# A change to a kernel

A Trainium2 kernel in raw Bass. Each change is traced through the code before it is run; then its result is given, and at the end why.

## The inputs

The reference program's inputs, by name, type and shape:

~~~text
L0_attn_hidden_states: float32 [4, 512, 512]
L0_attn_w_q_down: float32 [512, 192]
L0_attn_w_q_up_nope: float32 [192, 4096]
L0_attn_w_q_up_rope: float32 [192, 2048]
L0_attn_w_kv_down: float32 [512, 64]
L0_attn_w_k_rope: float32 [512, 64]
L0_attn_w_uk: float32 [4096, 64]
L0_attn_w_uv: float32 [4096, 64]
L0_attn_w_out: float32 [4096, 512]
L0_ffn_W_base: float32 [512, 512]
L0_ffn_b_base: float32 [512]
L0_ffn_lora_A: float32 [16, 8, 512]
L0_ffn_lora_B: float32 [16, 512, 8]
L0_ffn_router_W: float32 [16, 512]
L0_ffn_router_b: float32 [16]
L0_ffn_domain_prior: float32 [16]
L0_ffn_active: int32 [4]
~~~

## The kernel

This version passes the check below. Parts that the changes do not touch are left out, as marked.

~~~python
from contextlib import ExitStack
import numpy as np
import concourse.bass as bass
from concourse import mybir
F32 = mybir.dt.float32
F32R = mybir.dt.float32r
BF16 = mybir.dt.bfloat16
I32 = mybir.dt.int32
ALU = mybir.AluOpType
ACT = mybir.ActivationFunctionType
AX = mybir.AxisListType.X
P = 128
NB, S, D = 4, 512, 512
ST = S // P
KC = D // P
H = 32
QL, KVL, DN, DR, DV = 192, 64, 128, 64, 128
HD = KVL + DR
HALF = DR // 2
NE, R = 4, 8
NZ = NE * R
# ... lines 22 to 27 left out
PAIRS = H // 2
STEPS = 3 * ST
FIRST, DOWN = ST, 2 * ST
OH = D // 2
W0 = OH + NZ + NE
WB = W0 + OH
DC = QL + KVL + DR
UNITS = 5
# ... lines 36 to 48 left out
HEAD_BLOCKS = 11
# ... lines 50 to 52 left out
TAIL = UNITS + 1
ACT_BANKS = (0, 2, 4)
# ... lines 55 to 64 stand in the diff
    wavelengths = f(2.0 * np.pi) / freqs
    ramp = np.clip((wavelengths / f(4096.0) - f(1.0)) / f(32.0 - 1.0), f(0.0), f(1.0))
    inv_freq = freqs / (f(1.0) - ramp + ramp * f(40.0))
    angle = np.arange(S, dtype=f)[:, None] * inv_freq[None, :]
    cos = np.cos(angle).astype(f).reshape(ST, P, HALF).transpose(1, 0, 2)
    sin = np.sin(angle).astype(f).reshape(ST, P, HALF).transpose(1, 0, 2)
    cosT = np.cos(angle).astype(f).T
# ... lines 72 to 80 stand in the diff
        sbuf_start = (nc.sbuf_base + 31) // 32 * 32
        sbuf_end = nc.sbuf_usable_end
        cursor = [sbuf_start]
        def place(name, shape, dt, at=None):
            size = int(np.prod(shape[1:])) * mybir.dt.size(dt)
            size = (size + 31) // 32 * 32
            where = cursor if at is None else at
            t = nc.alloc_sbuf_tensor_at(name, list(shape), dt, offset=where[0])
            where[0] += size
            assert where[0] <= sbuf_end, (name, where[0] - sbuf_end)
            return t
        wb_hi = place("wb_hi", [P, KC, WB], F32R)
        wb_lo = place("wb_lo", [P, KC, WB], F32R)
        lora_up = place("lora_up", [P, D], F32R)
        wd_hi = place("wd_hi", [P, KC, DC], F32R)
# ... lines 96 to 99 left out
        x_sb = place("x_sb", [P, ST, D], F32)
# ... lines 101 to 107 left out
        ident = place("ident", [P, P], F32)
# ... lines 109 to 119 left out
        warm_slot = small[0:1, 56:60]
        region_a = [cursor[0]]
# ... lines 122 to 138 stand in the diff
        zT_hi = [place(f"zT_hi{i}", [P, P], F32R, rb) for i in range(2)]
# ... lines 140 to 146 stand in the diff
        down_nat = place("down_nat", [P, KC, DC], F32, rb)
        active_sb = place("active_sb", [1, NE], I32, rb)
        gate_row = place("gate_row", [1, 2 * NE], F32, rb)
        prior_raw = place("prior_raw", [P, NE], F32, rb)
        bias_nat = place("bias_nat", [P, KC], F32, rb)
        after_staging = rb[0]
        rb = [region_b0]
# ... lines 154 to 164 left out
        uv_nat = [place(f"uv_nat{i}", [P, 2, KVL], F32, after_outputs) for i in range(SLOTS_OUT)]
        cosT = place("cosT", [P, S], F32, after_outputs)
        sinT = place("sinT", [P, S], F32, after_outputs)
        after_scores, turned_home = [after_outputs[0]], [after_outputs[0]]
        qT_hi = [place(f"qT_hi{i}", [P, 2, S], F32R, after_outputs) for i in range(2)]
# ... lines 170 to 176 stand in the diff
        Y = [ctx.enter_context(nc.psum_tensor(f"Y{i}", [P, 2, 512], F32)) for i in range(2)]
        XZ = [ctx.enter_context(nc.psum_tensor(f"XZ{i}", [P, 2, 512], F32)) for i in range(2)]
        X, Z = [xz[:, 0, :] for xz in XZ], [xz[:, 1, :] for xz in XZ]
# ... lines 180 to 186 stand in the diff
        last_out_ps = (Y[0][:, 1, :], Y[1][:, 0, :], Y[1][:, 1, :], Y[0][:, 0, :])
        def f32(t):
            return t.bitcast(F32)
        active_in, x_in = sem("active_in"), [sem(f"x_in{t}") for t in range(ST)]
        tables_in, ffn_in, lora_in, gate_in = sem("tables_in"), sem("ffn_in"), sem("lora_in"), sem("gate_in")
        down_in, rope_in, uk_in = sem("down_in"), sem("rope_in"), sem("uk_in")
        nope_in = [sem(f"nope_in{i}") for i in range(2)]
# ... lines 194 to 207 stand in the diff
        G4 = H // 4
        FOLDS_FIRST = (8,)
# ... lines 210 to 220 left out
        zT_ps, zT_hi_set, zT_lo_set = sem("zT_ps"), sem("zT_hi_set"), sem("zT_lo_set")
        y_done, x_updated, z_static = sem("y_done"), sem("x_updated"), sem("z_static")
        x_out = [sem(f"x_out{t}") for t in range(ST)]
        down_ps, down_set, k_cos_set, k_rot_set = sem("down_ps"), sem("down_set"), sem("k_cos_set"), sem("k_rot_set")
        ckT_ps, ckT_hi, ckT_lo = sem("ckT_ps"), sem("ckT_hi"), sem("ckT_lo")
# ... lines 226 to 230 left out
        q_done, q_rot_set, q_sum_set = sem("q_done"), sem("q_rot_set"), sem("q_sum_set")
        qT_hi_set, qT_lo_set = sem("qT_hi_set"), sem("qT_lo_set")
# ... lines 233 to 273 left out
        def probT_unit(v):
# ... lines 275 to 277 left out
            at = HEAD_BLOCKS * (k % 2) + k // 2
# ... lines 279 to 283 left out
        def copy_probT(eng, do, b, g, v):
            pair = 16 * b + BODY_PAIRS * g + v // UNITS
            eng.wait_ge(probT_done, 80 * b + BODY * g + v + 1)
            if known(g, v, UNITS):
                eng.wait_ge(pv_done, pair)
            if eng.engine == nc.scalar.engine:
                do.activation(probT_unit(v), bank_unit(v), ACT.Copy).then_inc(probT_by_act, 1)
# ... lines 291 to 297 stand in the diff
        LAST_PAIR = PAIRS - 1
        with nc.Block() as block:
            @block.sync
            def _(sp):
                def store(b, t, last):
                    sp.wait_ge(x_updated, 8 * b + 4 + (0 if last else ST) + t + 1)
                    sp.dma_start(out[bass.ds(b, 1), t * P:(t + 1) * P, :].rearrange("a p d -> (a p) d"),
                                 x_sb[:, t, :]).then_inc(x_out[t], 16)
                def move(b, t):
                    sp.wait_ge(x_out[t], 16 * (b + 1))
                    sp.dma_start(x_sb[:, t, :], x_next[t][:]).then_inc(x_moved[t // 2], 16)
                def sequence(b):
                    sp.wait_ge(scores_ps, SLOTS * (b + 1))
                    for t in range(ST):
                        sp.dma_start(x_next[t][:], hidden[bass.ds(b + 1, 1), t * P:(t + 1) * P, :]
                                     .rearrange("a p d -> (a p) d")).then_inc(x_in[t], 16)
# ... lines 314 to 320 left out
                def load_out(r):
                    for j in range(SLOTS_OUT):
# ... lines 323 to 333 stand in the diff
                        sp.dma_start(rope_bb[64 * j:64 * j + 64, :, :],
# ... lines 335 to 342 stand in the diff
                        a = sp.value_load(active_sb[0:1, e:e + 1], min_val=0, max_val=lora_A.shape[0] - 1)
                        chosen.append(a)
                        sp.dma_start(lora_nat[e * R:(e + 1) * R, :],
# ... lines 346 to 369 stand in the diff
                    for j in range(2):
                        sp.dma_start(cosT[64 + 32 * j:96 + 32 * j, :], rope_cosT).then_inc(turns_in, 16)
# ... lines 372 to 376 left out
                for i in range(2):
                    sp.wait_ge(x_moved[i], 32 * (NB - 1) + 1)
                for t in range(ST):
                    sp.wait_ge(x_out[t], 16 * NB)
            @block.gpsimd
            def _(pool):
# ... lines 383 to 396 left out
                def down_deviations(b, s):
                    d, at = 4 * b + s - DOWN, slice(s, s + 1)
# ... lines 399 to 418 left out
                def qT_low(m, head, par, cols=slice(0, S)):
                    pool.wait_ge(qT_hi_set, m + 1)
                    nc.gpsimd.tensor_tensor(qT_lo[par][:, head, cols], q_sums[par][:, head, cols],
                                            f32(qT_hi[par][:, head, cols]), ALU.subtract).then_inc(qT_lo_set, 1)
                def first_queries(b):
                    pool.wait_ge(down_shift_set, 4 * (b + 1))
                    m = q_index(b + 1, 0, 0)
                    for head in range(2):
                        q_sum(m + head, head, 0)
                        qT_low(m + head, head, 0)
                        if head == 0:
                            pool.wait_ge(qT_lo_set, m + 1)
                def opening_queries():
                    for j, (head, cols) in enumerate(FIRST_PARTS):
                        if j:
                            before, where = FIRST_PARTS[j - 1]
                            qT_low(j - 1, before, 0, where)
                            pool.wait_ge(qT_lo_set, j)
                        q_sum(j, head, 0, cols)
                    qT_low(3, 1, 0, LATE)
                def opening():
                    pool.memset(ident[:], 0.0).then_inc(ident_set, 1)
                    pool.memset(mask[:], 0.0).then_inc(ident_set, 1)
                    pool.memset(up_nat[:], 0.0).then_inc(up_zeroed, 1)
# ... lines 443 to 449 left out
                    pool.wait_ge(ident_set, 2)
                    pool.affine_select(out=ident[:], in_=ident[:], compare_op=ALU.not_equal, fill=1.0, base=0,
                                       pattern=[[-1, P]], channel_multiplier=1).then_inc(ident_set, 1)
# ... lines 453 to 455 left out
                    pool.wait_ge(ident_set, 3)
# ... lines 457 to 515 left out
            def _(pe):
# ... lines 517 to 555 left out
                def transpose_z(b, s):
                    pe.wait_ge(za_set, ffn_tile_of(b, s) + 1)
                    nc.tensor.transpose(Z[0][:, 0:P], za[ffn_of(b, s) % 2][:].rearrange("p a z -> p (a z)"),
                                        ident[:]).then_inc(zT_ps, 1)
                def lora(b, s):
                    f = ffn_tile_of(b, s)
                    pe.wait_ge(zT_hi_set, f + 1)
                    pe.wait_ge(zT_lo_set, f + 1)
# ... lines 564 to 569 left out
                def transpose_down(b, s):
                    d = 4 * (b + 1) + s - DOWN
                    pe.wait_ge(down_set, d + 1)
                    pe.wait_ge(k_rot_set, d + 1)
# ... lines 574 to 593 stand in the diff
                    last.then_inc(loraT_ps, 1)
                    pe.wait_ge(up_filled, 1)
# ... lines 596 to 625 stand in the diff
                    j = i % SLOTS_OUT
                    pe.wait_ge(out_in[j], 32 * (i // SLOTS_OUT + 1))
                    if i in (0, 1):
                        pe.wait_ge(x_updated, ST)
                    elif i < PAIRS // 2:
# ... lines 631 to 636 stand in the diff
                                                wout_nat[j][:, h, :], start=True, stop=True, tile_position=(0, 64 * h))
                    last.then_inc(outw_ps, 1)
# ... lines 639 to 641 left out
                    nc.tensor.matmul(gate_ps, cosT[0:1, 0:P], gate_row[:], start=True, stop=True).then_inc(gate_spread, 1)
# ... lines 643 to 661 stand in the diff
                        pe.wait_ge(xT_hi_set, s - FIRST + 1)
# ... lines 663 to 672 left out
                        ffn_products(-1, s, 0, transposes)
# ... lines 674 to 697 stand in the diff
                    pe.wait_ge(down_hi_set, 1)
                    pe.wait_ge(down_lo_set, 1)
                    pe.wait_ge(fold_hi, G4)
                    pe.wait_ge(fold_lo, G4)
                    pe.wait_ge(x_updated, ST)
                    for s in range(DOWN, STEPS):
                        if s == DOWN + 1:
                            pe.wait_ge(outw_lo, PAIRS // 2)
                        elif s >= DOWN + 2:
                            pe.wait_ge(ckT_hi, s - DOWN - 1)
                            pe.wait_ge(ckT_lo, s - DOWN - 1)
# ... lines 709 to 724 left out
                def steps(b, order):
                    for i, s in enumerate(order):
# ... lines 727 to 741 left out
                        if i == MIXED - 2:
                            pe.wait_ge(ckT_hi, 4 * (b + 2))
                            pe.wait_ge(ckT_lo, 4 * (b + 2))
# ... lines 745 to 752 left out
                def q_products(m, n, head, bank, cols=slice(0, S)):
                    hi, lo, rest = (w[:, 2 * n + head, :]
                                    for w in (wq1_hi, wq1_lo, wq2))
                    parts = ((hi, cq_hi[:, 0, cols]), (lo, cq_hi[:, 0, cols]), (hi, cq_lo[:, 0, cols]),
                             (rest, cq_hi[:, 1, cols]), (rest, cq_lo[:, 1, cols]))
                    for j, (w, c) in enumerate(parts):
                        last = nc.tensor.matmul(bank[:, cols], w, c, start=(j == 0), stop=(j == 4))
# ... lines 760 to 766 stand in the diff
                    par = (u // UNITS) % 2
                    members = [(c, (i + 1) * P, qT_hi[par][:, h, i * P:(i + 1) * P], qT_lo[par][:, h, i * P:(i + 1) * P])
                               for h, i, c in MEMBERS[u % UNITS]]
                    bank = score_ps[u % 2]
# ... lines 771 to 778 left out
                def transpose_probs(b, g, v):
# ... lines 780 to 786 left out
                    for h, i, c in MEMBERS[v % UNITS]:
                        for j in range(i + 1):
                            at = slice(c + j * P, c + (j + 1) * P)
# ... lines 790 to 820 left out
                def output_products(two, buffer, t, k, bank):
                    rows = slice((ST - 1 - t) * P, (ST - t) * P)
# ... lines 823 to 870 left out
            def _(act):
# ... lines 872 to 875 left out
                def z_high(b, s):
                    act.wait_ge(zT_ps, ffn_tile_of(b, s) + 1)
                    nc.scalar.activation(zT_hi[ffn_of(b, s) % 2][:], Z[0][:, 0:P], ACT.Copy).then_inc(zT_hi_set, 1)
# ... lines 879 to 882 left out
                def down_copies(b, s):
                    t, d = s - DOWN, 4 * (b + 1) + s - DOWN
                    act.wait_ge(k_cos_set, d + 1)
                    flat, bank = down[s % 2][:].rearrange("p a r -> p (a r)"), banks_of(b, s)[:, 0, :]
                    nc.scalar.activation(flat[:, 0:QL], bank[:, 0:QL], ACT.Copy)
                    nc.scalar.activation(flat[:, QL:2 * P + KVL], bank[:, P:QL + KVL], ACT.Copy)
                    nc.scalar.activation(ckv[:, t, :], bank[:, QL:QL + KVL], ACT.Copy).then_inc(down_set, 1)
                def ckT_high(b, s):
                    bank = banks_of(b, s)[:, 1, :]
                    rows = slice((s - DOWN) * P, (s - DOWN + 1) * P)
                    act.wait_ge(ckT_ps, 4 * (b + 1) + s - DOWN + 1)
# ... lines 894 to 917 stand in the diff
                    nc.scalar.activation(wo_hi[:, i, :], outw_bank(i), ACT.Copy).then_inc(outw_hi, 1)
                def opening_queries():
                    ckT_high(-1, STEPS - 1)
# ... lines 921 to 939 stand in the diff
                    act.wait_ge(upT_ps, 1)
                    nc.scalar.activation(lora_up[:], weights_ps[0], ACT.Copy).then_inc(up_hi, 1)
# ... lines 942 to 944 left out
                    for s in range(FIRST, DOWN):
# ... lines 946 to 948 left out
                            xT_high(-1, s + 1)
# ... lines 950 to 965 stand in the diff
                        output_hi(i)
                    for s in range(DOWN, STEPS):
                        if s > DOWN:
                            ckT_high(-1, s - 1)
                        if s + 1 < STEPS:
# ... lines 971 to 1059 left out
            def _(dve):
# ... lines 1061 to 1097 left out
                def gate_rows(b, s):
                    f, bank, nth = ffn_tile_of(b, s), banks_of(b, s), ffn_of(b, s) - (FIRST if first(b + 1) else 0)
# ... lines 1100 to 1120 left out
                def update_rows(b, s):
                    dve.wait_ge(y_done, ffn_tile_of(b, s) + 1)
                    x = x_tile(b, s).rearrange("p (a o) -> p a o", a=2)
                    nc.vector.scalar_tensor_tensor(out=x, in0=banks_of(b, s)[:, :, 0:OH], scalar=0.5, in1=x,
                                                   op0=ALU.mult, op1=ALU.add).then_inc(x_updated, 1)
# ... lines 1126 to 1136 left out
                def ckT_low(b, s):
                    bank = banks_of(b, s)[:, 1, :]
                    rows = slice((s - DOWN) * P, (s - DOWN + 1) * P)
                    dve.wait_ge(ckT_hi, 4 * (b + 1) + s - DOWN + 1)
                    nc.vector.tensor_tensor(cq_lo[:, 0, rows], bank[:, 0:P], f32(cq_hi[:, 0, rows]), ALU.subtract)
                    nc.vector.tensor_tensor(cq_lo[0:64, 1, rows], bank[0:64, P:2 * P], f32(cq_hi[0:64, 1, rows]),
                                            ALU.subtract)
# ... lines 1144 to 1155 stand in the diff
                    for j in range(2):
# ... lines 1157 to 1169 stand in the diff
                                            bank[64:P, 256:512].rearrange("p (h r) -> p h r", h=4),
                                            f32(wq2[64:P, heads, 0:KVL]), ALU.subtract).then_inc(fold_lo, 1)
                def down_norms(part):
                    if part < 2:
                        for s in (DOWN + 2 * part, DOWN + 2 * part + 1):
                            dve.wait_ge(x_updated, s - DOWN + 1)
                            row_stats(-1, s)
                    elif part == 2:
                        dve.wait_ge(stats_set, 2 * ST)
                        for s in range(DOWN, STEPS):
                            last = row_moments(s)
                        last.then_inc(var_set, 1)
                    elif part == 3:
                        deviations(2, DOWN, ST, 3)
                    elif part < 6:
                        norm(DOWN + part - 4)
                def output_lo(i):
                    if i == 0:
                        dve.wait_ge(rope_lo_set, 2)
                    dve.wait_ge(outw_hi, i + 1)
# ... lines 1190 to 1212 stand in the diff
                    dve.wait_ge(stats_set, ST)
# ... lines 1214 to 1218 left out
                    nc.vector.tensor_tensor(wb_lo[:, :, OH:W0], weights_ps[1][:, 0:KC * (NZ + NE)]
                                            .rearrange("p (c n) -> p c n", c=KC), f32(wb_hi[:, :, OH:W0]),
                                            ALU.subtract).then_inc(lora_lo_set, 1)
# ... lines 1222 to 1224 left out
                    nc.vector.tensor_tensor(lora_up[64:P, :], weights_ps[0][64:P, :], f32(lora_up[64:P, :]),
                                            ALU.subtract).then_inc(up_lo, 1)
# ... lines 1227 to 1231 left out
                    for s in range(FIRST, DOWN):
# ... lines 1233 to 1238 left out
                        if s + 1 < DOWN:
                            xT_low(-1, s + 1)
# ... lines 1241 to 1256 stand in the diff
                    for i in FOLDS_FIRST:
                        output_lo(i)
                    for s in range(DOWN, STEPS):
                        if DOWN < s < STEPS - 1:
# ... lines 1261 to 1347 left out
                def q_rotary(m, head, par, bank, cols=slice(0, S)):
                    q_scaled(m, head, par, bank, cols)
                    q_turns(m, head, par, bank, cols)
# ... lines 1351 to 1380 left out
                def attend(b, more):
                    def work(g, u):
# ... lines 1383 to 1389 left out
                        if within(g, u, SLOTS - 1):
                            dve.wait_ge(scores_ps, 80 * b + BODY * g + u + 1)
                            for m, (_, i, c) in enumerate(MEMBERS[k]):
                                w = (i + 1) * P
                                bank = score_ps[u % 2][:, c:c + w]
# ... lines 1395 to 1421 left out
def kernel(**inputs):
    import numpy as _np
    import concourse.bacc as _bacc
# ... lines 1425 to 1433 stand in the diff
        arrays[f"in_{name}_dram"] = a
        args.append(nc.dram_tensor(f"in_{name}_dram", a.shape, F32, kind="ExternalInput").ap())
    args.append(nc.dram_tensor("out_0_dram", (NB, S, D), F32, kind="ExternalOutput").ap())
    build(nc, *args)
    r = _run(nc, [arrays], core_ids=[0])
    return r.results[0]["out_0_dram"]
~~~

## The check

Each version is built for the chip and then run in the instruction-level simulator with its race detector on. The run must end, and the outputs must be finite and agree with the reference within bounds. A version can fail by a data race, a semaphore race, a deadlock, NaN or inf, wrong values, a read of memory that it has not written, or a refusal by the build. The simulator fills memory that was never written with NaN and refuses most reads of bytes that still belong to an earlier tile.

## Change 1, to the kernel above

~~~diff
--- before.py
+++ after.py
@@ -55,10 +55,6 @@
 SLOTS_OUT = 4
 ACT_COPIES = (1, 1, 2, 2, 3)
 DVE_COPIES = (0, 1, 1, 2, 2)
-_INS = ["L0_attn_hidden_states", "L0_attn_w_q_down", "L0_attn_w_q_up_nope", "L0_attn_w_q_up_rope",
-        "L0_attn_w_kv_down", "L0_attn_w_k_rope", "L0_attn_w_uk", "L0_attn_w_uv", "L0_attn_w_out",
-        "L0_ffn_W_base", "L0_ffn_b_base", "L0_ffn_lora_A", "L0_ffn_lora_B", "L0_ffn_router_W",
-        "L0_ffn_router_b", "L0_ffn_domain_prior", "L0_ffn_active"]
 def rope_tables():
     f = np.float32
     freqs = f(1.0) / f(10000.0) ** (np.arange(0, DR, 2, dtype=f) / f(DR))
@@ -72,9 +68,8 @@
     sinT = np.sin(angle).astype(f).T
     return (np.ascontiguousarray(cos), np.ascontiguousarray(np.stack([sin, -sin], axis=2)),
             np.ascontiguousarray(cosT), np.ascontiguousarray(np.concatenate([sinT, -sinT], axis=0)))
-def build(nc, hidden, w_q_down, w_q_up_nope, w_q_up_rope, w_kv_down, w_k_rope, w_uk, w_uv, w_out,
-          W_base, b_base, lora_A, lora_B, router_W, router_b, domain_prior, active,
-          rope_cos, rope_sin, rope_cosT, rope_sinT, out):
+def build(nc, hidden, w_down, nope_T, w_q_up_rope, uk_T, uv, w_out, base_T, bias, lora_A, lora_B,
+          router_W, router_b, domain_prior, active, rope_cos, rope_sin, rope_cosT, rope_sinT, out):
     with ExitStack() as ctx:
         def sem(name):
             return ctx.enter_context(nc.semaphore(name))
@@ -122,17 +117,13 @@
         wo_hi = place("wo_hi", [P, PAIRS, D], F32R)
         wo_lo = place("wo_lo", [P, PAIRS, D], F32R)
         region_b0 = cursor[0]
-        nope_a = place("nope_a", [P, H, DN], F32, region_a)
-        nope_b = place("nope_b", [64, H, DN], F32, region_a)
+        nope_sb = place("nope_sb", [P, H, QL], F32, region_a)
         rope_a = place("rope_a", [P, H, DR], F32, region_a)
         rope_bb = place("rope_bb", [P, H, DR], F32, region_a)
         uk_sb = place("uk_sb", [P, H, KVL], F32, region_a)
-        nopeT_a = [place(f"nopeT_a{i}", [P, 4, P], F32, region_a) for i in range(2)]
-        nopeT_b = [place(f"nopeT_b{i}", [P, 4, 64], F32, region_a) for i in range(2)]
         assert region_a[0] <= region_b0
         rb = [region_b0]
         xn = [place(f"xn{i}", [P, D], F32, rb) for i in range(2)]
-        base_staging = [rb[0]]
         xT_hi = [place(f"xT_hi{i}", [P, KC, P], F32R, rb) for i in range(2)]
         xT_lo = [place(f"xT_lo{i}", [P, KC, P], F32R, rb) for i in range(2)]
         za = [place(f"za{i}", [P, 2, 64], F32, rb) for i in range(2)]
@@ -140,7 +131,6 @@
         zT_lo = [place(f"zT_lo{i}", [P, P], F32R, rb) for i in range(2)]
         down = [place(f"down{i}", [P, 3, P], F32, rb) for i in range(2)]
         k_sin = place("k_sin", [P, 2, HALF], F32, rb)
-        wbase_nat = place("wbase_nat", [P, KC, D], F32, base_staging)
         lora_nat = place("lora_nat", [NZ + NE, D], F32, rb)
         up_nat = place("up_nat", [P, KC, P], F32, rb)
         up_b = place("up_b", [P, KC, NE, R], F32, rb)
@@ -170,7 +160,8 @@
         qT_lo = [place(f"qT_lo{i}", [P, 2, S], F32R, after_outputs) for i in range(2)]
         q_turned = [place(f"q_turned{i}", [P, 2, S], F32, turned_home) for i in range(2)]
         q_sums = [place(f"q_sums{i}", [P, 2, S], F32, turned_home) for i in range(2)]
-        fold_staging = [after_scores[0]]
+        fold_staging, base_staging = [after_scores[0]], [after_scores[0]]
+        base_sb = place("base_sb", [P, KC, D], F32, base_staging)
         wout_nat = [place(f"wout_nat{i}", [P, 2, D], F32, fold_staging) for i in range(SLOTS_OUT)]
         x_homes = [after_scores[0] + at for at in (4096, 12288, 6144, 14336)]
         x_next = [place(f"x_next{t}", [P, D], F32, [x_homes[t]]) for t in range(ST)]
@@ -180,7 +171,7 @@
         score_ps, probT_ps = X, Z
         o_ps, out_ps, qT_ps = Y[0][:, 0, :], Y[0][:, 1, :], (Y[1][:, 0, :], Y[1][:, 1, :])
         weights_ps = (Z[0], Y[1][:, 1, :])
-        nopeTa_ps, nopeTb_ps, fold_banks = (Y[0][:, 0, :], X[0]), (Y[0][:, 1, :], Z[0]), (Y[1][:, 0, :], Y[1][:, 1, :])
+        fold_banks = (Y[1][:, 0, :], Y[1][:, 1, :], Y[0][:, 0, :], Y[0][:, 1, :])
         def outw_bank(i):
             return (X[1], Z[1])[i % 2] if i < PAIRS // 2 else (Y[0][:, 0, :], Y[0][:, 1, :], Z[0])[(i - PAIRS // 2) % 3]
         gate_ps = Y[0][:, 0, 0:2 * NE]
@@ -194,14 +185,13 @@
         out_in = [sem(f"out_in{i}") for i in range(SLOTS_OUT)]
         ident_set, mask_set, up_zeroed, consts_set = sem("ident_set"), sem("mask_set"), sem("up_zeroed"), sem("consts_set")
         up_filled = sem("up_filled")
-        baseT_ps, base_hi, base_lo = sem("baseT_ps"), sem("base_hi"), sem("base_lo")
+        base_hi, base_lo = sem("base_hi"), sem("base_lo")
         loraT_ps, lora_hi_set, lora_lo_set = sem("loraT_ps"), sem("lora_hi_set"), sem("lora_lo_set")
         upT_ps, up_hi, up_lo = sem("upT_ps"), sem("up_hi"), sem("up_lo")
         gate_spread, prior_eps = sem("gate_spread"), sem("prior_eps")
         prior_ln, prior_set = sem("prior_ln"), sem("prior_set")
         down_hi_set, rope_hi_set = sem("down_hi_set"), sem("rope_hi_set")
         down_lo_set, rope_lo_set = sem("down_lo_set"), sem("rope_lo_set")
-        nopeT_ps, nopeTa_set, nopeTb_set = sem("nopeT_ps"), sem("nopeTa_set"), sem("nopeTb_set")
         fold_ps, fold_hi, fold_lo = sem("fold_ps"), sem("fold_hi"), sem("fold_lo")
         outw_ps, outw_hi, outw_lo = sem("outw_ps"), sem("outw_hi"), sem("outw_lo")
         stats_set = sem("stats_set")
@@ -291,7 +281,8 @@
             else:
                 do.tensor_copy(probT_unit(v), bank_unit(v)).then_inc(probT_by_dve, 1)
         EARLY, LATE = slice(0, 3 * P), slice(3 * P, S)
-        FIRST_PARTS = ((0, EARLY), (1, EARLY), (0, LATE), (1, LATE))
+        FIRST_PARTS = ((0, EARLY), (0, LATE), (1, LATE), (1, EARLY))
+        FIRST_NEEDS = {0: 2, 1: 3, 3: 4}
         def q_index(b, n, head):
             return 32 * b + 2 + 2 * n + head
         SLOTS = UNITS * PAIRS
@@ -323,11 +314,8 @@
                         i = SLOTS_OUT * r + j
                         if not first(r):
                             sp.wait_ge(outw_ps, i - SLOTS_OUT + 1)
-                        rows = bass.ds(i * (2 * DV), 2 * DV)
-                        sp.dma_start(uv_nat[j][:], w_uv[rows, :]
-                                     .rearrange("(h d) r -> d h r", d=DV)).then_inc(out_in[j], 16)
-                        sp.dma_start(wout_nat[j][:], w_out[rows, :]
-                                     .rearrange("(h d) o -> d h o", d=DV)).then_inc(out_in[j], 16)
+                        sp.dma_start(uv_nat[j][:], uv[i, :, :, :]).then_inc(out_in[j], 16)
+                        sp.dma_start(wout_nat[j][:], w_out[i, :, :, :]).then_inc(out_in[j], 16)
                 def load_rope():
                     sp.dma_start(rope_a[:], w_q_up_rope[0:P, :].rearrange("q (h d) -> q h d", d=DR)).then_inc(rope_in, 16)
                     for j in range(2):
@@ -335,8 +323,7 @@
                                      w_q_up_rope[P:QL, :].rearrange("q (h d) -> q h d", d=DR)).then_inc(rope_in, 16)
                 def opening():
                     sp.dma_start(active_sb[:], active.unsqueeze(0)).then_inc(active_in, 16)
-                    sp.dma_start(bias_nat[:], b_base.rearrange("(c p) -> p c", p=P),
-                                 allow_slow_non_contiguous=True).then_inc(lora_in, 16)
+                    sp.dma_start(bias_nat[:], bias).then_inc(lora_in, 16)
                     sp.wait_ge(active_in, 16)
                     chosen = []
                     for e in range(NE):
@@ -346,24 +333,18 @@
                                      lora_A[bass.ds(a, 1), :, :].rearrange("e r h -> (e r) h")).then_inc(lora_in, 16)
                         sp.dma_start(lora_nat[NZ + e:NZ + e + 1, :], router_W[bass.ds(a, 1), :]).then_inc(lora_in, 16)
                         sp.dma_start(up_b[:, :, e, :],
-                                     lora_B[bass.ds(a, 1), :, :].rearrange("e (c p) r -> p (e c) r", p=P)
+                                     lora_B[bass.ds(a, 1), :, :, :].rearrange("e p c r -> p (e c) r")
                                      ).then_inc(lora_in, 16)
                     for e, a in enumerate(chosen):
                         sp.dma_start(gate_row[:, e:e + 1], router_b[bass.ds(a, 1)].unsqueeze(0)).then_inc(gate_in, 16)
                         sp.dma_start(gate_row[:, NE + e:NE + e + 1],
                                      domain_prior[bass.ds(a, 1)].unsqueeze(0)).then_inc(gate_in, 16)
                     load_rope()
-                    sp.dma_start(down_nat[:, :, 0:QL], w_q_down.rearrange("(c p) n -> p c n", p=P)).then_inc(down_in, 16)
-                    sp.dma_start(down_nat[:, :, QL:QL + KVL],
-                                 w_kv_down.rearrange("(c p) n -> p c n", p=P)).then_inc(down_in, 16)
-                    sp.dma_start(down_nat[:, :, QL + KVL:DC],
-                                 w_k_rope.rearrange("(c p) n -> p c n", p=P)).then_inc(down_in, 16)
-                    sp.dma_start(nope_a[:, 16:32, :], w_q_up_nope[0:P, 16 * DN:32 * DN]
-                                 .rearrange("q (h d) -> q h d", d=DN)).then_inc(nope_in[1], 16)
-                    sp.dma_start(nope_b[:, 16:32, :], w_q_up_nope[P:QL, 16 * DN:32 * DN]
-                                 .rearrange("q (h d) -> q h d", d=DN)).then_inc(nope_in[1], 16)
+                    sp.dma_start(down_nat[:], w_down).then_inc(down_in, 16)
+                    sp.dma_start(nope_sb[:, 16:32, :], nope_T[:, 16:32, :]).then_inc(nope_in[1], 16)
                     sp.dma_start(cos_sb[:], rope_cos).then_inc(tables_in, 16)
                     sp.dma_start(sin_sb[:], rope_sin).then_inc(tables_in, 16)
+                    sp.wait_ge(base_lo, 2)
                     for r in range(PAIRS // SLOTS_OUT):
                         load_out(r)
                     sp.dma_start(sinT[64:P, :], rope_sinT).then_inc(turns_in, 16)
@@ -574,20 +555,9 @@
                     for a in range(3):
                         last = nc.tensor.transpose(banks_of(b, s)[:, 1, a * P:(a + 1) * P], down[s % 2][:, a, :], ident[:])
                     last.then_inc(ckT_ps, 1)
-                def transpose_base():
-                    pe.wait_ge(ident_set, 3)
-                    pe.wait_ge(ffn_in, 16)
-                    for c in range(KC):
-                        if c >= 2:
-                            pe.wait_ge(base_hi, c - 1)
-                            pe.wait_ge(base_lo, c - 1)
-                        for o in range(KC):
-                            last = nc.tensor.transpose(weights_ps[c % 2][:, o * P:(o + 1) * P],
-                                                       wbase_nat[:, o, c * P:(c + 1) * P], ident[:])
-                        last.then_inc(baseT_ps, 1)
                 def transpose_lora():
                     pe.wait_ge(lora_in, 16 * (3 * NE + 1))
-                    pe.wait_ge(base_lo, KC)
+                    pe.wait_ge(ident_set, 3)
                     for c in range(KC):
                         last = nc.tensor.transpose(weights_ps[1][:, c * (NZ + NE):(c + 1) * (NZ + NE)],
                                                    lora_nat[:, c * P:(c + 1) * P], ident[0:NZ + NE, 0:NZ + NE])
@@ -596,30 +566,20 @@
                     for o in range(KC):
                         last = nc.tensor.transpose(weights_ps[0][:, o * P:(o + 1) * P], up_nat[:, o, :], ident[:])
                     last.then_inc(upT_ps, 1)
-                def transpose_nope(g, j):
-                    for h in range(4):
-                        nc.tensor.transpose(nopeTa_ps[j][:, h * P:(h + 1) * P],
-                                            nope_a[:, 4 * g + h, :], ident[:])
-                    for h in range(4):
-                        last = nc.tensor.transpose(nopeTb_ps[j][:, h * 64:(h + 1) * 64],
-                                                   nope_b[:, 4 * g + h, :],
-                                                   ident[0:64, 0:64])
-                    last.then_inc(nopeT_ps, 1)
                 def fold_query(g):
-                    j = g % 2
-                    pe.wait_ge(nopeTa_set, g + 1)
-                    pe.wait_ge(nopeTb_set, g + 1)
-                    if g >= 2:
-                        pe.wait_ge(fold_hi, g - 1)
-                        pe.wait_ge(fold_lo, g - 1)
+                    j = g % 4
+                    if g >= 4:
+                        pe.wait_ge(fold_hi, g - 3)
+                        pe.wait_ge(fold_lo, g - 3)
                     for h in range(4):
                         uk = uk_sb[:, 4 * g + h, :]
-                        for c, parts in enumerate((nopeT_a[j][:, h, 0:64], nopeT_a[j][:, h, 64:P])):
-                            nc.tensor.matmul(fold_banks[j][64 * c:64 * c + 64, h * KVL:(h + 1) * KVL], parts, uk,
+                        for c in range(2):
+                            nc.tensor.matmul(fold_banks[j][64 * c:64 * c + 64, h * KVL:(h + 1) * KVL],
+                                             nope_sb[:, 4 * g + h, 64 * c:64 * c + 64], uk,
                                              start=True, stop=True, tile_position=(0, 64 * c))
                         for c in range(2):
                             last = nc.tensor.matmul(fold_banks[j][64 * c:64 * c + 64, 256 + h * KVL:256 + (h + 1) * KVL],
-                                                    nopeT_b[j][:, h, :], uk, start=True, stop=True,
+                                                    nope_sb[:, 4 * g + h, P:QL], uk, start=True, stop=True,
                                                     tile_position=(0, 64 * c))
                     last.then_inc(fold_ps, 1)
                 def fold_output(i):
@@ -631,6 +591,9 @@
                         pe.wait_ge(outw_lo, i - 1)
                     elif i >= PAIRS // 2 + 3:
                         pe.wait_ge(outw_lo, i - 2)
+                    else:
+                        pe.wait_ge(fold_hi, G4)
+                        pe.wait_ge(fold_lo, G4)
                     bank = outw_bank(i)
                     for h in range(2):
                         last = nc.tensor.matmul(bank[64 * h:64 * h + 64, :], uv_nat[j][:, h, :],
@@ -643,19 +606,20 @@
                 def opening_queries():
                     pe.wait_ge(ckT_hi, ST - 1)
                     pe.wait_ge(ckT_lo, ST - 1)
-                    for j, (head, cols) in enumerate(FIRST_PARTS):
-                        if j == 2:
-                            transpose_down(-1, STEPS - 1)
-                            pe.wait_ge(ckT_hi, ST)
-                            pe.wait_ge(ckT_lo, ST)
-                        if j >= 2:
-                            pe.wait_ge(q_rot_set, j - 1)
-                        q_products(j, 0, head, qT_ps[head], cols)
+                    for head in range(2):
+                        q_products(0, 0, head, qT_ps[head], EARLY)
+                    transpose_down(-1, STEPS - 1)
+                    pe.wait_ge(ckT_hi, ST)
+                    pe.wait_ge(ckT_lo, ST)
+                    for head in range(2):
+                        q_products(0, 0, head, XZ[1][:, head, :], LATE)
                 def opening():
-                    transpose_base()
+                    pe.wait_ge(ident_set, 3)
                     transpose_x(-1, FIRST)
                     transpose_lora()
                     pe.wait_ge(lora_lo_set, 1)
+                    pe.wait_ge(base_hi, 2)
+                    pe.wait_ge(base_lo, 2)
                     for s in range(FIRST, DOWN):
                         if s >= FIRST + 2:
                             pe.wait_ge(x_updated, s - FIRST - 1)
@@ -674,24 +638,20 @@
                         ffn_products(-1, s, 1)
                         if s > FIRST:
                             lora(-1, s - 1)
-                    pe.wait_ge(nope_in[0], 32)
+                    transpose_z(-1, DOWN - 1)
+                    pe.wait_ge(nope_in[0], 16)
+                    pe.wait_ge(uk_in, 16)
                     pe.wait_ge(prior_set, 1)
-                    transpose_nope(0, 0)
-                    transpose_z(-1, DOWN - 1)
+                    pe.wait_ge(x_updated, ST - 1)
+                    for g in range(2):
+                        fold_query(g)
                     lora(-1, DOWN - 1)
-                    pe.wait_ge(uk_in, 16)
-                    pe.wait_ge(zT_hi_set, ST)
-                    pe.wait_ge(zT_lo_set, ST)
-                    pe.wait_ge(x_updated, ST - 1)
-                    for g in range(G4):
-                        if g + 1 == G4 // 2:
-                            pe.wait_ge(nope_in[1], 32)
-                        if g + 1 < G4:
-                            transpose_nope(g + 1, (g + 1) % 2)
+                    for g in range(2, G4):
+                        if g == G4 // 2:
+                            pe.wait_ge(nope_in[1], 16)
                         fold_query(g)
-                        if g:
-                            fold_output(g - 1)
-                    fold_output(G4 - 1)
+                    for i in range(PAIRS // 2):
+                        fold_output(i)
                     transpose_x(-1, DOWN)
                     for i in FOLDS_FIRST:
                         fold_output(i)
@@ -760,7 +720,10 @@
                     last.then_inc(q_done, 1)
                 def scores(b, g, u):
                     n = 80 * b + BODY * g + u
-                    if u % UNITS < 2:
+                    if b == 0 and g == 0 and u < UNITS:
+                        if u in FIRST_NEEDS:
+                            pe.wait_ge(qT_lo_set, FIRST_NEEDS[u])
+                    elif u % UNITS < 2:
                         pe.wait_ge(qT_lo_set, q_index(b, BODY_PAIRS * g + u // UNITS, u % UNITS) + 1)
                     if known(g, u, 2):
                         pe.wait_ge(prob_set, n - 1)
@@ -894,24 +857,21 @@
                     nc.scalar.activation(cq_hi[:, :, rows], bank[:, 0:2 * P].rearrange("p (a q) -> p a q", a=2), ACT.Copy)
                     nc.scalar.activation(kT_hi[:, rows], bank[:, 2 * P:3 * P], ACT.Copy,
                                          scale=SCORE_SCALE).then_inc(ckT_hi, 1)
-                def base_high(c):
-                    act.wait_ge(baseT_ps, c + 1)
-                    nc.scalar.activation(wb_hi[:, c, 0:OH], weights_ps[c % 2][:, 0:OH], ACT.Copy)
-                    nc.scalar.activation(wb_hi[:, c, W0:WB], weights_ps[c % 2][:, OH:D], ACT.Copy).then_inc(base_hi, 1)
+                def base_high(half):
+                    act.wait_ge(ffn_in, 16)
+                    a, z = ((0, OH), (W0, WB))[half]
+                    nc.scalar.activation(wb_hi[:, :, a:z], base_sb[:, :, half * OH:(half + 1) * OH],
+                                         ACT.Copy).then_inc(base_hi, 1)
                 def rotary_hi(half):
                     act.wait_ge(rope_in, 48)
                     where, source = ((wq2, rope_bb), (wq1_hi, rope_a))[half]
                     nc.scalar.activation(where[:, :, KVL:HD], source[:], ACT.Copy).then_inc(rope_hi_set, 1)
-                def nopeTa_copy(g, j):
-                    act.wait_ge(nopeT_ps, g + 1)
-                    nc.scalar.activation(nopeT_a[j][:], nopeTa_ps[j].rearrange("p (h q) -> p h q", h=4),
-                                         ACT.Copy).then_inc(nopeTa_set, 1)
                 def query_hi(g):
                     act.wait_ge(fold_ps, g + 1)
                     nc.scalar.activation(wq1_hi[:, 4 * g:4 * g + 4, 0:KVL],
-                                         fold_banks[g % 2][:, 0:256].rearrange("p (h r) -> p h r", h=4), ACT.Copy)
+                                         fold_banks[g % 4][:, 0:256].rearrange("p (h r) -> p h r", h=4), ACT.Copy)
                     nc.scalar.activation(wq2[:, 4 * g:4 * g + 4, 0:KVL],
-                                         fold_banks[g % 2][:, 256:512].rearrange("p (h r) -> p h r", h=4),
+                                         fold_banks[g % 4][:, 256:512].rearrange("p (h r) -> p h r", h=4),
                                          ACT.Copy).then_inc(fold_hi, 1)
                 def output_hi(i):
                     act.wait_ge(outw_ps, i + 1)
@@ -921,19 +881,17 @@
                     for j, (head, cols) in enumerate(FIRST_PARTS):
                         qT_high(j, head, 0, cols)
                 def opening():
-                    act.dma_start(wbase_nat[:], W_base.rearrange("(c p) h -> p c h", p=P)).then_inc(ffn_in, 16)
-                    for t in range(ST):
+                    act.dma_start(x_sb[:, 0, :], hidden[0, 0:P, :]).then_inc(x_in[0], 16)
+                    act.dma_start(base_sb[:], base_T).then_inc(ffn_in, 16)
+                    for t in range(1, ST):
                         act.dma_start(x_sb[:, t, :], hidden[0, t * P:(t + 1) * P, :]).then_inc(x_in[t], 16)
-                    act.dma_start(uk_sb[:], w_uk.rearrange("(h d) r -> d h r", d=DN)).then_inc(uk_in, 16)
-                    for c in range(KC):
-                        base_high(c)
-                    act.dma_start(nope_a[:, 0:16, :], w_q_up_nope[0:P, 0:16 * DN]
-                                  .rearrange("q (h d) -> q h d", d=DN)).then_inc(nope_in[0], 16)
-                    act.dma_start(nope_b[:, 0:16, :], w_q_up_nope[P:QL, 0:16 * DN]
-                                  .rearrange("q (h d) -> q h d", d=DN)).then_inc(nope_in[0], 16)
+                    act.dma_start(uk_sb[:], uk_T).then_inc(uk_in, 16)
+                    act.dma_start(nope_sb[:, 0:16, :], nope_T[:, 0:16, :]).then_inc(nope_in[0], 16)
                     act.wait_ge(consts_set, 1)
                     nc.scalar.activation(warm_slot[:, 0:1], three_halves[0:1, :], ACT.Ln)
+                    base_high(0)
                     xT_high(-1, FIRST)
+                    base_high(1)
                     act.wait_ge(loraT_ps, 1)
                     nc.scalar.activation(wb_hi[:, :, OH:W0], weights_ps[1][:, 0:KC * (NZ + NE)]
                                          .rearrange("p (c n) -> p c n", c=KC), ACT.Copy).then_inc(lora_hi_set, 1)
@@ -950,16 +908,14 @@
                         gate_exponentials(-1, s)
                         if s >= DOWN - 2:
                             rotary_hi(s - DOWN + 2)
-                    nopeTa_copy(0, 0)
                     z_high(-1, DOWN - 1)
-                    act.wait_ge(down_in, 48)
-                    nc.scalar.activation(wd_hi[:], down_nat[:], ACT.Copy).then_inc(down_hi_set, 1)
                     for g in range(G4):
-                        if g + 1 < G4:
-                            nopeTa_copy(g + 1, (g + 1) % 2)
                         query_hi(g)
-                        if g:
-                            output_hi(g - 1)
+                        if g == 3:
+                            act.wait_ge(down_in, 16)
+                            nc.scalar.activation(wd_hi[:], down_nat[:], ACT.Copy).then_inc(down_hi_set, 1)
+                    for i in range(G4 - 1):
+                        output_hi(i)
                     output_hi(G4 - 1)
                     xT_high(-1, DOWN)
                     for i in FOLDS_FIRST:
@@ -1144,12 +1100,11 @@
                     nc.vector.scalar_tensor_tensor(out=kT_lo[:, rows], in0=bank[:, 2 * P:3 * P], scalar=SCORE_SCALE,
                                                    in1=f32(kT_hi[:, rows]), op0=ALU.mult,
                                                    op1=ALU.subtract).then_inc(ckT_lo, 1)
-                def base_low(c):
-                    dve.wait_ge(base_hi, c + 1)
-                    nc.vector.tensor_tensor(wb_lo[:, c, 0:OH], weights_ps[c % 2][:, 0:OH], f32(wb_hi[:, c, 0:OH]),
-                                            ALU.subtract)
-                    nc.vector.tensor_tensor(wb_lo[:, c, W0:WB], weights_ps[c % 2][:, OH:D], f32(wb_hi[:, c, W0:WB]),
-                                            ALU.subtract).then_inc(base_lo, 1)
+                def base_low(half):
+                    dve.wait_ge(base_hi, half + 1)
+                    a, z = ((0, OH), (W0, WB))[half]
+                    nc.vector.tensor_tensor(wb_lo[:, :, a:z], base_sb[:, :, half * OH:(half + 1) * OH],
+                                            f32(wb_hi[:, :, a:z]), ALU.subtract).then_inc(base_lo, 1)
                 def fill_up():
                     dve.wait_ge(lora_in, 16 * (3 * NE + 1))
                     dve.wait_ge(up_zeroed, 1)
@@ -1157,13 +1112,9 @@
                         nc.vector.tensor_copy(up_nat[:, :, 64 * j:64 * j + NZ], up_b[:].rearrange("p c e r -> p c (e r)"))
                         last = nc.vector.tensor_copy(up_nat[:, :, 64 * j + NZ:64 * j + NZ + 1], bias_nat[:].unsqueeze(2))
                     last.then_inc(up_filled, 1)
-                def nopeTb_copy(g, j):
-                    dve.wait_ge(nopeT_ps, g + 1)
-                    nc.vector.tensor_copy(nopeT_b[j][:], nopeTb_ps[j][:, 0:256].rearrange("p (h q) -> p h q", h=4)
-                                          ).then_inc(nopeTb_set, 1)
                 def query_lo(g):
                     dve.wait_ge(fold_hi, g + 1)
-                    bank, heads = fold_banks[g % 2], slice(4 * g, 4 * g + 4)
+                    bank, heads = fold_banks[g % 4], slice(4 * g, 4 * g + 4)
                     nc.vector.tensor_tensor(wq1_lo[:, heads, 0:KVL], bank[:, 0:256].rearrange("p (h r) -> p h r", h=4),
                                             f32(wq1_hi[:, heads, 0:KVL]), ALU.subtract)
                     nc.vector.tensor_tensor(wq2[64:P, heads, 0:KVL],
@@ -1190,23 +1141,22 @@
                     nc.vector.tensor_tensor(wo_lo[:, i, :], outw_bank(i), f32(wo_hi[:, i, :]),
                                             ALU.subtract).then_inc(outw_lo, 1)
                 def opening_queries():
-                    for j, (head, cols) in enumerate(FIRST_PARTS):
-                        if j == 2:
-                            ckT_low(-1, STEPS - 1)
-                        q_rotary(j, head, 0, qT_ps[head], cols)
+                    q_rotary(0, 0, 0, qT_ps[0], EARLY)
+                    ckT_low(-1, STEPS - 1)
+                    for head in range(2):
+                        q_rotary(2 + head, head, 0, XZ[1][:, head, :], LATE)
+                    q_rotary(1, 1, 0, qT_ps[1], EARLY)
                 def opening():
                     nc.vector.memset(f32(cq_lo[64:P, 1, :]), 0.0)
-                    base_low(0)
-                    base_low(1)
                     dve.wait_ge(x_in[0], 16)
                     nc.vector.bn_stats(stats[:, 0, :], x_sb[:, 0, :]).then_inc(stats_set, 1)
                     dve.wait_ge(stats_set, 1)
                     row_moments(FIRST).then_inc(var_set, 1)
-                    base_low(2)
-                    base_low(3)
                     deviations(0, FIRST, 1, 1)
                     norm(FIRST)
+                    base_low(0)
                     fill_up()
+                    base_low(1)
                     for t in range(1, ST):
                         dve.wait_ge(x_in[t], 16)
                         nc.vector.bn_stats(stats[:, t, :], x_sb[:, t, :]).then_inc(stats_set, 1)
@@ -1241,16 +1191,16 @@
                         gate_logits(-1, s)
                         gate_rows(-1, s)
                     update_rows(-1, DOWN - 2)
-                    nopeTb_copy(0, 0)
                     z_low(-1, DOWN - 1)
-                    update_rows(-1, DOWN - 1)
                     for g in range(G4):
-                        if g + 1 < G4:
-                            nopeTb_copy(g + 1, (g + 1) % 2)
                         query_lo(g)
+                        if g == 1:
+                            update_rows(-1, DOWN - 1)
                         if g:
-                            output_lo(g - 1)
-                        down_norms(g)
+                            down_norms(g - 1)
+                    down_norms(G4 - 1)
+                    for i in range(G4 - 1):
+                        output_lo(i)
                     output_lo(G4 - 1)
                     dve.wait_ge(tables_in, 32)
                     xT_low(-1, DOWN)
@@ -1425,9 +1375,29 @@
     from concourse import mybir as _mybir
     from concourse.bass_utils import run_bass_kernel_spmd as _run
     nc = _bacc.Bacc("TRN2", target_bir_lowering=False, num_devices=1, dynamic_dma_scratch_size=4096)
+    def at(name):
+        return _np.asarray(inputs[name])
     arrays, args = {}, []
-    for name in _INS:
-        a = _np.ascontiguousarray(inputs[name])
+    down = _np.concatenate([at("L0_attn_w_q_down"), at("L0_attn_w_kv_down"), at("L0_attn_w_k_rope")], axis=1)
+    laid = {
+        "hidden": at("L0_attn_hidden_states"),
+        "w_down": down.reshape(KC, P, DC).transpose(1, 0, 2),
+        "nope_T": at("L0_attn_w_q_up_nope").reshape(QL, H, DN).transpose(2, 1, 0),
+        "w_q_up_rope": at("L0_attn_w_q_up_rope"),
+        "uk_T": at("L0_attn_w_uk").reshape(H, DN, KVL).transpose(1, 0, 2),
+        "uv": at("L0_attn_w_uv").reshape(PAIRS, 2, DV, KVL).transpose(0, 2, 1, 3),
+        "w_out": at("L0_attn_w_out").reshape(PAIRS, 2, DV, D).transpose(0, 2, 1, 3),
+        "base_T": at("L0_ffn_W_base").T.reshape(KC, P, D).transpose(1, 0, 2),
+        "bias": at("L0_ffn_b_base").reshape(KC, P).T,
+        "lora_A": at("L0_ffn_lora_A"),
+        "lora_B": at("L0_ffn_lora_B").reshape(-1, KC, P, R).transpose(0, 2, 1, 3),
+        "router_W": at("L0_ffn_router_W"),
+        "router_b": at("L0_ffn_router_b"),
+        "domain_prior": at("L0_ffn_domain_prior"),
+        "active": at("L0_ffn_active"),
+    }
+    for name, a in laid.items():
+        a = _np.ascontiguousarray(a)
         arrays[f"in_{name}_dram"] = a
         args.append(nc.dram_tensor(f"in_{name}_dram", a.shape, _mybir.dt.from_np(a.dtype), kind="ExternalInput").ap())
     for name, a in zip(("rope_cos", "rope_sin", "rope_cosT", "rope_sinT"), rope_tables()):
~~~

### Trace

1. The diff, hunk by hunk.
 - `_INS` is removed. `build` takes host-laid arrays (`w_down`, `nope_T`, `uk_T`, `uv`, `base_T`, `bias`).
 - `region_a`: `nope_sb` replaces `nope_a`, `nope_b` and the `nopeT_*` tiles. `wbase_nat` goes, and `base_sb` is placed at `after_scores[0]`.
 - PSUM: `fold_banks` becomes four banks, Y[1] then Y[0]. The nope banks and `baseT_ps`, `nopeT*` semaphores go.
 - `FIRST_PARTS` is reordered and `FIRST_NEEDS` is added.
 - SP: loads are simplified, and `base_lo` 2 is awaited before `load_out`.
 - PE: base and nope transposes go; folds, `fold_output` waits, `opening_queries` and `scores` waits change.
 - ACT: base copies are per half; load order, fold order and `wd_hi` position change.
 - DVE: base, fold and opening-query order change. `kernel` lays the arrays out.

2. Layouts. Old `weights_ps` held, on partition p of chunk c, W_base[o, cP+p]. `base_T` is `.T.reshape(KC, P, D).transpose(1, 0, 2)`, giving the same [p, c, o]. Halves 0:256 and 256:512 go to columns `(0, OH)` and `(W0, WB)`, as before. `nope_T` is [d, h, q], and `fold_query` takes q 0:64, 64:128 and 128:192 as stationary operands with `uk` [d, r], the same products. `uk_T`, `uv`, `w_out`, `bias` and `lora_B` match the old rearranged views. This closes.

3. Does `base_sb` share bytes with something live? It is 4*512*4 = 8192 bytes, the home of `wout_nat[0]` and `wout_nat[1]`. SP has `sp.wait_ge(base_lo, 2)` before `load_out`; `base_low(1)` waits `base_hi` 2, so both engines' reads precede the loads. The old code loaded all four wout slots (16384 bytes) there with no wait in the opening, so no other buffer in it is live that early. Closed.

4. Is `region_a` overwritten early? It starts where `wo_hi` starts. `nope_sb` takes 32*192*4 = 24576 bytes, `rope_a` up to 32768 (`wo_hi` 12 to 15), `rope_bb` up to 40960 (`wo_lo` 0 to 3), `uk_sb` up to 49152 (`wo_lo` 4 to 7). ACT calls `output_hi` only after `query_hi(7)`, which waits `fold_ps` 8, so every read of `nope_sb` and `uk_sb` is over. `output_lo(0)` waits `rope_lo_set` 2. Total 49152 is below 65536. Closed.

5. Do folds 0 and 1 hit tile 7's bank while `lora(-1, DOWN - 1)` is pending? The old code also wrote Y[1] after only `x_updated` 3, and Y[0] after `prior_set`; `fold_output(0)` into X[1] needs `x_updated` ST. That places tile 7 in XZ[1] and tile 6 in Y[1], although `banks_of` is left out. New folds 0 and 1 wait `x_updated` ST-1. Fold 4 waits `fold_hi` 1 and `fold_lo` 1, fold 7 waits 4 and 4; bank g%4 is then read out. For i = 8, 9, 10 the new `else` awaits `fold_hi` and `fold_lo` G4, so they are met before 8 and 9 reuse Y[0]. The dropped `zT_*_set` waits are made inside `lora`. Closed.

6. Deadlock? DVE runs `norm(FIRST)`, `base_low(0)`, `fill_up`, `base_low(1)`. ACT runs `base_high(0)`, `xT_high`, `base_high(1)`. The transpose between them needs only the norm and `ident_set` 3, and the lora loads are issued before SP's `base_lo` wait. No cycle appears here.

7. Opening queries, PE and DVE. PE emits (0, EARLY), (1, EARLY), (0, LATE), (1, LATE), so `q_done` 1 to 4. DVE turns indices 0, 2, 3, 1: parts (0, EARLY), (0, LATE), (1, LATE), (1, EARLY), which is the new `FIRST_PARTS` order. The LATE products go to XZ[1], after `ckT_hi` and `ckT_lo` ST have been awaited. ACT follows `FIRST_PARTS`. Bodies of `q_scaled` and `q_turns` are left out. These three engines agree.

8. Does Pool agree? Its `opening_queries` has no hunk. For j = 1, 2, 3 it does `before, where = FIRST_PARTS[j - 1]` and `qT_low(j - 1, before, 0, where)`: low parts of (0, EARLY), (0, LATE), (1, LATE). After the loop stands `qT_low(3, 1, 0, LATE)`. Under the old order part 3 was (1, LATE). Under the new order part 3 is (1, EARLY). So (1, LATE) is done twice and (1, EARLY) never.

9. What do those bytes hold? `turned_home` and `after_outputs` start at the same address; two `q_turned` tiles cover the two `qT_hi` tiles, so `q_sums` lies exactly on `qT_lo`. The subtraction is in place. The second (1, LATE) pass therefore computes lo - hi, and (1, EARLY) keeps the whole sum. Head 1 of pair 0 in sequence 0 then scores roughly zero on its last rows and double on the others. These are finite, wrong numbers.

10. Is the second write ordered against PE's reads? New `scores` waits `qT_lo_set` by `FIRST_NEEDS = {0: 2, 1: 3, 3: 4}`. `MEMBERS` is left out, but the needs fit the parts: unit 0 waits for both parts of head 0, unit 1 becomes ready when the third part, (1, LATE), is ready, and unit 3 needs (1, EARLY). So unit 1 reads `qT_lo[0][:, 1, 384:512]` once `qT_lo_set` is 3.

11. Pool's fourth operation waits only `pool.wait_ge(qT_hi_set, 4)` inside `qT_low`, after `q_sum(3)`. Nothing there waits for a PE matmul. `known(g, u, 2)` concerns bank reuse, so nothing seen in `scores` makes unit 1 wait for `qT_lo_set` 4. PE reads columns 384:512 while Pool is free to rewrite them. The Trainium skill's architecture overview says the engines run in parallel and order only through semaphores. This is an unordered read and write of the same SBUF bytes.

12. Could the (1, EARLY) read be a race too? Unit 3 waits 4, and `qT_low(3)` comes after `qT_hi_set` 4, itself after the fourth sum, so that read is ordered and merely wrong. Those bytes are written, so no NaN arises from them.

13. Weighing: loads, aliases and folds close. The stale `qT_low(3, 1, 0, LATE)` gives wrong values on every schedule. The same instruction also writes bytes that unit 1 may already be reading, and the race detector would meet that during the run, before outputs are compared. The forecast is a data race on `qT_lo[0]`, with wrong values as the second possibility.

Verdict before the run: it fails with a data race (chance of passing: 4 in 100).

### Result

The version read memory that it had not written, or went out of bounds.

~~~text
RuntimeError: Attempt to read data for sbuf tensor q_sums0_127 (id: 84) accessed memory that's potentially conflicting with
  - qT_lo0_123 (line 83, 
~~~

## Trying a fix

Steps 8 and 9 found this fault. The message names the sum tile `q_sums0_127` and `qT_lo0_123`, which share bytes: `qT_low(3, 1, 0, LATE)` reads `q_sums[0]` where its own earlier pass already wrote `qT_lo[0]`, and in this run the refused read came before any race was reported. The message is cut after line 83.

~~~diff
--- before.py
+++ after.py
@@ -417,5 +417,5 @@
                             pool.wait_ge(qT_lo_set, j)
                         q_sum(j, head, 0, cols)
-                    qT_low(3, 1, 0, LATE)
+                    qT_low(3, 1, 0, EARLY)
                 def opening():
                     pool.memset(ident[:], 0.0).then_inc(ident_set, 1)
~~~

Pool's last low part now matches the fourth entry of `FIRST_PARTS`, so each part is subtracted once, each sum is read before its bytes become `qT_lo`, and unit 1's columns are not rewritten. No count or space changes. What remains is a fault hidden so far: the waits of `FIRST_NEEDS` against the left-out `MEMBERS`, or a reuse of XZ[1] or Y[0] by the first scores and folds. Chance of passing: 83 in 100.

The patched version passed the check.

The pass confirms that the stale entry was the only fault that this check meets; it was not run on a chip. The patch cures it with one word, adds no wait and gives up nothing of the change. That unit 1's columns are no longer rewritten rests on `MEMBERS`, which is left out, and so does the fit of `FIRST_NEEDS`. The message does not name the instruction, so the pass is what ties it to this call.

## Why change 1 failed

In most reads, bytes shared by two names may be read only under the name that wrote them last. The rule comes from the check, which refuses most reads of bytes that belong to another tile. Before the change the fourth entry of `FIRST_PARTS` was `(1, LATE)`, so the hard-coded last call read a sum that `q_sum` had just written, once for each part.

A chip would be harmed too (not run). The code settles it: the second pass leaves low minus high in the LATE columns, and the EARLY columns keep the whole sum as their low part.

The trace in hindsight. Steps 8 and 9 found the line and the shared bytes, but step 13 went wrong: "the race detector would meet that during the run, before outputs are compared." It ranked a race against PE first and never tested the in-place read against the stated rule on overlapping tiles. `pool.wait_ge(qT_lo_set, j)` puts the third write before the fourth read on every schedule, so the fourth read meets bytes of `qT_lo[0]` on every schedule, while the race of step 11 rests on `MEMBERS`, which is left out.

Step 12 called PE's read of the EARLY columns "ordered and merely wrong". Those bytes were last written as `q_sums[0]`, so reading them as `qT_lo[0]` would likely be refused as well.

The patched version lacks the race of step 11: its fourth call writes EARLY, and `FIRST_NEEDS` holds unit 3 back until `qT_lo_set` is 4. That no earlier unit reads those columns rests on `MEMBERS` as well.

To carry over. When a tuple of parts is reordered, check every call that hard-codes one of its entries. Where two names share bytes and one overwrites the other in place, check that no part is read again under the old name.
